# A change to a kernel

A Trainium2 kernel in raw Bass for eight cores. Each change is traced through the code before it is run; then its result is given, and at the end why.

## The inputs

The reference program's inputs, by name, type and shape, before any split over the cores:

~~~text
L0_attn_x: float32 [4, 4096, 2048]
L0_attn_Wq: float32 [2048, 2048]
L0_attn_bq: float32 [2048]
L0_attn_Wk: float32 [2048, 2048]
L0_attn_bk: float32 [2048]
L0_attn_Wv: float32 [2048, 2048]
L0_attn_bv: float32 [2048]
L0_attn_Wo: float32 [2048, 2048]
L0_attn_bo: float32 [2048]
L0_ffn_ln_w: float32 [2048]
L0_ffn_ln_b: float32 [2048]
L0_ffn_W1: float32 [8192, 2048]
L0_ffn_b1: float32 [8192]
L0_ffn_W2: float32 [2048, 8192]
L0_ffn_b2: float32 [2048]
~~~

## The kernel

This version passes the check below. Parts that the changes do not touch are left out, as marked.

~~~python
import math
import numpy as np
import concourse.bass as bass
import concourse.mybir as mybir
F32 = mybir.dt.float32
BF16 = mybir.dt.bfloat16
I32 = mybir.dt.int32
I16 = mybir.dt.int16
I8 = mybir.dt.int8
AF = mybir.ActivationFunctionType
ALU = mybir.AluOpType
AX = mybir.AxisListType
B, S, E, H, D = 4, 4096, 2048, 16, 128
F1 = 8192
T = 2048
KT = E // 128
INVSQ = 1.0 / math.sqrt(D)
EPS = 1e-5
QCLAMP = 2.0 ** -40
EXPMASK = 0x7F800000
INVBASE = 254 << 23
EXPMASK16 = 0x7F80
INVBASE16 = 254 << 7
MAGIC = 12582912.0
RSQ_SEED = 0x5F3759DF
SQ_SEED = 0x1FBD1DF5
GUARD = 1.06
UNITS = ([("V", 0, 0), ("V", 1, 0), ("K", 0, 0), ("Q", 0, 0), ("V", 2, 0), ("K", 1, 0), ("Q", 1, 0),
          ("K", 2, 0), ("Q", 2, 0), ("K", 3, 0), ("Q", 3, 0), ("V", 3, 0)]
         + [("V", 0, 1), ("K", 0, 1), ("K", 1, 1), ("V", 1, 1), ("K", 2, 1), ("K", 3, 1), ("V", 2, 1), ("V", 3, 1)])
PERIODS = [(u, b) for b in range(4) for u in (0, 1)]
for _u in range(2, len(UNITS)):
    PERIODS += [(_u, b) for b in (range(4) if UNITS[_u][2] == 0 else range(4, 8))]
NP_ = len(PERIODS)
NE = 4 * NP_
USLOT = [0, 1, 2] + [k % 2 for k in range(len(UNITS) - 3)]
UUSE = [sum(1 for w in range(u) if USLOT[w] == USLOT[u]) for u in range(len(UNITS))]
ULAST = [max(p for p in range(NP_) if PERIODS[p][0] == u) for u in range(len(UNITS))]
NQ = 128
def period_of(kind, g, b):
    u = UNITS.index((kind, g, 0 if b < 4 else 1))
    return PERIODS.index((u, b))
def pe_order():
    first = [[p for p, (u, b) in enumerate(PERIODS) if u == w] for w in range(len(UNITS))]
    slots = []
    slots += [(first[1][0], s) for s in range(4)]
    for b in (1, 2):
        slots += [(first[u][b], s) for u in (0, 1) for s in (1, 3)]
    slots += [(p, s) for p in first[4] for s in (1, 3)]
    slots += [(first[11][0], 3)] + [(p, s) for p in first[11][1:] + first[12][:1] for s in (1, 3)][:7]
    tiles = {x: 4 + k for k, x in enumerate(slots)}
    due = None
    for p, (u, b) in enumerate(PERIODS):
        for s in range(4):
            if p == 0:
                yield ("T", s)
            yield ("E", 4 * p + s)
            if s == 1 and due is not None:
                yield ("N", due)
                due = None
            if (p, s) in tiles:
                yield ("T", tiles[p, s])
        if UNITS[u][0] != "V":
            due = p
ORDER = list(pe_order())
QAFTER = {}
def _spread():
    slack, done = 0.0, 0
    first = 4 * ULAST[2] + 3
    for n, (what, i) in enumerate(ORDER):
        if what == "E":
            slack += 3.5 - (0.0 if UNITS[PERIODS[i // 4][0]][0] == "V" else 2.4)
            if i < first:
                slack = 0.0
        elif what == "T":
            slack -= 5.0
        elif what == "N":
            slack -= 0.7
        if slack >= 9.3:
            QAFTER[n] = 1
            done += 1
            slack -= 9.3
    return done
QA = _spread()
NC_, ND_ = 16, (8, 5, 3)
NB_ = NQ - QA - NC_ - sum(ND_)
QB = QA + NB_
assert QB % 2 == 0 and QB >= 64
VW = 130
XSLOT = [i % 4 if i < 16 else i % 2 for i in range(32)]
XUSE = [sum(1 for w in range(i) if XSLOT[w] == XSLOT[i]) for i in range(32)]
XPREV = [max([w for w in range(i) if XSLOT[w] == XSLOT[i]], default=None) for i in range(32)]
XLOADS = {j: [i for i in range(32) if XPREV[i] is not None and XPREV[i] - 1 == j] for j in range(-1, 32)}
LASTQ = max(u for u in range(12) if UNITS[u][0] != "V")
def b_chunk(gq):
    return (gq + 1) * NB_ // 64 > gq * NB_ // 64
F1_ORDER = [("F1", 0, 0), ("F1", 0, 1), ("F1", 1, 0), ("F2", 0), ("F1", 1, 1), ("F1", 2, 0), ("F2", 1),
            ("F1", 2, 1), ("F1", 3, 0), ("F2", 2), ("F1", 3, 1), ("F2", 3)]
HALVES = [x[1:] for x in F1_ORDER if x[0] == "F1"]
F2_PARTS = [[(16 * t + e, a) for e in range(16) for a in range(2)] for t in range(3)]
F2_PARTS.append([(48 + 8 * g + e, a) for g in range(2) for a in range(2) for e in range(8)])
F2_SEQ = [x for part in F2_PARTS for x in part]
GSLOT = {(0, 0): 0, (0, 1): 1, (1, 0): 2, (1, 1): 0, (2, 0): 1, (2, 1): 2, (3, 0): 0, (3, 1): 1}
def build():
    nc = bass.Bass("TRN2", target_bir_lowering=False)
    sems = {}
    def sem(name):
        if name not in sems:
            sems[name] = nc.alloc_semaphore(name)
        return sems[name]
    def din(name, shape, dtype=F32):
        return nc.dram_tensor(name, shape, dtype, kind="ExternalInput").ap()
# ... lines 113 to 131 left out
    outT = nc.dram_tensor("outT", [KT, 128, T], F32, kind="ExternalOutput").ap()
    def dtmp(name, shape, dtype):
        return nc.dram_tensor(name, shape, dtype, kind="Internal").ap()
# ... lines 135 to 145 left out
    def const(name, shape, dtype):
        size = int(np.prod(shape[1:])) * (2 if dtype in (BF16, I16) else 4)
        t = nc.alloc_sbuf_tensor_at(name, shape, dtype, offset=top[0])
        top[0] += (size + 31) // 32 * 32
        return t
# ... lines 151 to 155 left out
    bo_s = const("bo_s", [128, KT], F32)
    b1_s = const("b1_s", [128, 64], F32)
    b2_s = const("b2_s", [128, KT], F32)
    boe = const("boe", [128, KT], F32)
# ... lines 160 to 172 left out
    KB = 1024
    def at(name, shape, dtype, kb):
        return nc.alloc_sbuf_tensor_at(name, shape, dtype, offset=R0 + int(kb * KB))
# ... lines 176 to 191 left out
    wos = [at("wo_a", [128, KT, 512], BF16, 64), at("wo_b", [128, KT, 512], BF16, 188)]
# ... lines 193 to 204 left out
    acs = at("acs", [128, 8, 512], F32, 80)
# ... lines 206 to 212 left out
    acl = at("acl", [128, 2, 512], F32, 190)
    h2 = at("h2", [128, 2, 512], BF16, 194)
    fo = at("fo", [128, 512], BF16, 196)
    ob = at("ob", [128, 3, 512], F32, 198)
    psum = nc.alloc_psum_tensor("psum", [128, 8, 512], F32)
    def bk(i):
        return psum[:, i, :]
    def av_part(s):
        return psum[:, 4 + 2 * s:6 + 2 * s, 0:2 * VW].rearrange("p b (j c) -> p b j c", c=VW)
    def at_part(s):
        return psum[:, 4 + 2 * s:6 + 2 * s, 384:512].bitcast(BF16)
    def ln_slot(i):
        return i if i < 16 else 16 + i % 2
    def tp_half(n):
        return psum[:, 5 + n % 2, :].bitcast(BF16)
    def v_evict_count(e):
        a = sum(1 for x in range(e + 1) if UNITS[PERIODS[x // 4][0]][0] == "V")
        return a, e + 1 - a
    EV = [v_evict_count(e) for e in range(NE)]
    def is_v(e):
        return UNITS[PERIODS[e // 4][0]][0] == "V"
    def wait_evicted(eng, e):
        if is_v(e):
            eng.wait_ge(sem("s_vev"), EV[e][0])
        else:
            eng.wait_ge(sem("v_rope"), EV[e][1])
    def wait_stored(eng, p):
        eng.wait_ge(sem(f"st_done{p % 2}"), 16 * (p // 2 + 1))
    NORMS = [i for what, i in ORDER if what == "N"]
    NCOL = {}
# ... lines 243 to 248 left out
    def bcast_mid(a2d, n, m):
        return bass.AP(a2d.tensor, a2d.offset, [a2d.ap[0], [0, n], [1, m]])
    def bcast_in(a2d, n, m):
        return bass.AP(a2d.tensor, a2d.offset, [a2d.ap[0], [1, n], [0, m]])
    def chunk_src(c):
        src = w1h if c < 64 else w2h
        c = c % 64
        return src[c // 2, :, (c % 2) * 2048:(c % 2 + 1) * 2048]
    NQK = sum(1 for e in range(NE) if not is_v(e))
    with nc.Block() as blk:
        @blk.gpsimd
        def _(g):
            g.memset(ones[:], 1.0).then_inc(sem("g_ones"), 1)
            g.dma_start(ident[:], eye).then_inc(sem("c_id"), 16)
            def load_unit(u):
                kind, grp, _ = UNITS[u]
                src = {"V": wv_u, "K": wk_u, "Q": wq_u}[kind]
                s = USLOT[u]
                for k4 in range(4):
                    g.dma_start(wsl[s][:, 4 * k4:4 * k4 + 4, :],
                                src[grp, :, k4 * 2048:(k4 + 1) * 2048]).then_inc(sem(f"w_ld{s}"), 16)
            load_unit(0)
            for dst, src, name in ((bq_s, bqT, "c_bq"), (bk_s, bkT, "c_bk"), (bv_s, bvT, "c_bv"),
                                   (bo_s, boT, "c_bo"), (b1_s, b1T, "c_b1"), (b2_s, b2T, "c_b2")):
                g.dma_start(dst[:], src).then_inc(sem(name), 16)
            g.wait_ge(sem("s_xn"), 1)
            load_unit(1)
            g.wait_ge(sem("s_xn"), 8)
            load_unit(2)
            g.dma_start(cosb[:], cosT[:, 0:T]).then_inc(sem("c_cos"), 16)
            g.dma_start(ssb[:], ssT[:, 0:T]).then_inc(sem("c_ss"), 16)
            def rope_sum(e, nr):
                p = e // 4
                g.wait_ge(sem("v_rope"), nr + 1)
                if e % 4 == 0 and p >= 2:
                    wait_stored(g, p - 2)
                g.tensor_tensor(stage[:, p % 2, e % 4, 0:512], t1[:, nr % 2, :], t2[:, nr % 2, :],
                                ALU.add).then_inc(sem("v_st"), 1)
            after = {}
            for u in range(3, len(UNITS)):
                prev = max(w for w in range(u) if USLOT[w] == USLOT[u])
                after.setdefault(4 * ULAST[prev] + 3, []).append(u)
            nr = 0
            for e in range(NE):
# ... lines 293 to 301 left out
                if e == 4 * ULAST[18] - 1:
# ... lines 303 to 308 left out
                    g.dma_start(nall[:].rearrange("p a b -> p (a b)"), nsrc).then_inc(sem("nm_ld"), 16)
            def load_wo(wu):
                for k4 in range(4):
                    g.dma_start(wos[wu % 2][:, 4 * k4:4 * k4 + 4, :],
                                wo_u[wu, :, k4 * 2048:(k4 + 1) * 2048]).then_inc(sem(f"wo_ld{wu % 2}"), 16)
            g.wait_ge(sem("t_e"), NE)
            load_wo(0)
            g.wait_ge(sem("v_prep"), 16)
            load_wo(1)
            def load_q(c):
                if c >= NQ:
                    return
                g.dma_start(qin[:, c % 2, :], chunk_src(c)).then_inc(sem(f"q_ldp{c % 2}"), 16)
            def after_q(c):
                g.wait_ge(sem("v_q"), c + 1)
                if c % 2 == 1:
                    et, gg = divmod(c // 2 - 32, 2)
                    g.dma_start(w2q[et, :, gg * 4096:(gg + 1) * 4096],
                                qout2[:].rearrange("p a b -> p (a b)")).then_inc(sem("q_st2"), 16)
                load_q(c + 2)
            for c in range(QB, NQ):
                if c == QB + 4:
                    g.wait_ge(sem("t_c"), 16)
                    load_wo(2)
                if c == QB + 8:
                    g.wait_ge(sem("t_c"), 32)
                    load_wo(3)
                after_q(c)
            g.wait_ge(sem("s_c"), 64)
            for r in range(64 + 1):
                if r < 64:
                    tb, et = r // 16, r % 16
                    tok = slice(tb * 512, (tb + 1) * 512)
                    if r == 0:
                        for p in range(8):
                            g.wait_ge(sem(f"ac_st{p}"), 16 * 8)
                        g.wait_ge(sem("xnt_st"), 16 * 4)
                    if r >= 2:
                        g.wait_ge(sem("v_out"), r - 1)
                    g.dma_start(xft[:, r % 2, :], xnT_h[et, :, tok]).then_inc(sem(f"xf_ld{r % 2}"), 16)
                    g.dma_start(acl[:, r % 2, :], acc_h[et, :, tok]).then_inc(sem(f"ac_ld{r % 2}"), 16)
                    if r >= 3:
                        g.wait_ge(sem(f"o_st{r % 3}"), 16 * (r // 3))
                    g.dma_start(ob[:, r % 3, :], xT[et, :, tok]).then_inc(sem(f"xo_ld{r % 3}"), 16)
                if r >= 1:
                    q = r - 1
                    g.wait_ge(sem("v_out"), q + 1)
                    g.dma_start(outT[q % 16, :, (q // 16) * 512:(q // 16 + 1) * 512],
                                ob[:, q % 3, :]).then_inc(sem(f"o_st{q % 3}"), 16)
            for p in range(3):
                g.wait_ge(sem(f"o_st{p}"), 16 * len(range(p, 64, 3)))
        @blk.sync
        def _(sy):
            def load_x(i):
                if XPREV[i] is not None:
                    sy.wait_ge(sem("s_xn"), XPREV[i] + 1)
                sy.dma_start(xb[XSLOT[i]][:], xs[i * 128:(i + 1) * 128, :]).then_inc(sem(f"x_ld{XSLOT[i]}"), 16)
            def load_q(c):
                if c >= QB + 2:
                    return
                if c < 2:
                    sy.wait_ge(sem("t_e"), 4 * ULAST[2] + 4)
                sy.dma_start(qin[:, c % 2, :], chunk_src(c)).then_inc(sem(f"q_ld{c % 2}"), 16)
            def after_q(c):
                sy.wait_ge(sem("v_q"), c + 1)
                if c % 2 == 1:
                    if c < 64:
                        pair = c // 2
                        for s in range(2):
                            dst = w1q[2 * pair + s].rearrange("(a b) x -> b a x", a=2)
                            src = qout[64 * s:64 * s + 64].rearrange("b (a x) o -> b a (x o)", a=2)
                            sy.dma_start(dst, src).then_inc(sem("q_st"), 16)
                    else:
                        et, gg = divmod(c // 2 - 32, 2)
                        sy.dma_start(w2q[et, :, gg * 4096:(gg + 1) * 4096],
                                     qout[:].rearrange("p a b -> p (a b)")).then_inc(sem("q_st"), 32)
                load_q(c + 2)
            def load_head(h):
                s = h % 2
                if h >= 2:
                    sy.wait_ge(sem("t_s"), 64 * (h - 1))
                grp = h // 4
                need = ([period_of("K", grp, b) for b in range(8)] + [period_of("Q", grp, b) for b in range(4)]
                        + [period_of("V", grp, b) for b in range(8)])
                for par in range(2):
                    wait_stored(sy, max(p for p in need if p % 2 == par))
                sy.dma_start(kts[s][:], k_t[h]).then_inc(sem(f"k_ld{s}"), 16)
                sy.dma_start(qts[s][:], q_t[h]).then_inc(sem(f"qh_ld{s}"), 16)
                if h >= 2:
                    sy.wait_ge(sem("t_p"), 64 * (h - 1))
                sy.dma_start(vhs[s][:].rearrange("p a b -> p (a b)"), v_h[h]).then_inc(sem(f"v_ld{s}"), 16)
            def load_head0():
                sy.wait_ge(sem("s_tp"), 64)
                load_head(0)
            for i in [0, 1, 2, 3] + XLOADS[-1]:
                load_x(i)
            c = 0
            for n, (what, i) in enumerate(ORDER):
                if what == "T":
                    for w in XLOADS[i]:
                        load_x(w)
                if what == "E" and i == 4 * ULAST[2] + 3:
                    load_q(0)
                    load_q(1)
                for _ in range(QAFTER.get(n, 0)):
                    after_q(c)
                    c += 1
                for b in range(4):
                    if what == "E" and i == 4 * ULAST[5 + b] + 3:
                        sy.wait_ge(sem("s_tp"), 8 * (b + 1))
                        sy.dma_start(xnT_h[:, :, b * 512:(b + 1) * 512].rearrange("a p t -> p a t"),
# ... lines 420 to 429 left out
            def load_p(m):
                if m >= 1:
                    sy.wait_ge(sem("v_hb"), m)
                sy.dma_start(hf32[:], xs[m * 128:(m + 1) * 128, :]).then_inc(sem("p_ld"), 16)
# ... lines 434 to 448 left out
            assert c == QB
            def load_xlt(tb, kt):
                if kt == 0 and tb >= 2:
                    sy.wait_ge(sem("t_f"), 64 * (tb - 1))
                sy.dma_start(xlt[tb % 2][:, kt, :],
                             xlq_h[tb * 512:(tb + 1) * 512, kt * 128:(kt + 1) * 128],
                             transpose=True).then_inc(sem(f"xl_ld{tb % 2}"), 16)
            def load_w1(f):
                t_, a = HALVES[f // 32]
                ot = a * 32 + f % 32
                if f >= 4:
                    sy.wait_ge(sem("t_f"), f - 3)
                sy.dma_start(w1t[:, f % 4].rearrange("p a b -> p (a b)"),
                             w1q[ot]).then_inc(sem(f"w1_ld{f % 4}"), 16)
            def load_w2(m):
                r, a = F2_SEQ[m]
                et = r % 16
                if m >= 4:
                    sy.wait_ge(sem("t_w2"), m - 3)
                sy.dma_start(w2t[:, m % 4].rearrange("p a b -> p (a b)"),
                             w2q[et, :, a * 4096:(a + 1) * 4096]).then_inc(sem(f"w2_ld{m % 4}"), 16)
            sy.wait_ge(sem("t_p"), 1024)
            sy.wait_ge(sem("v_av"), 64)
            sy.wait_ge(sem("xlq_st"), 16 * 16)
            for kt in range(KT):
                load_xlt(0, kt)
            sy.wait_ge(sem("q_st"), 32 * (QB // 2))
            for f in range(4):
                load_w1(f)
            f = m = 0
            for step in F1_ORDER:
# ... lines 480 to 486 left out
                else:
                    if step[1] == 0:
                        sy.wait_ge(sem("q_st2"), 16 * ((NQ - QB) // 2))
                    for k in range(32):
                        load_w2(m)
# ... lines 492 to 495 left out
        def _(t):
# ... lines 497 to 499 left out
            for what, i in ORDER:
                if what == "T":
                    t.wait_ge(sem("s_xn"), i + 1)
                    for hf in range(2):
                        if ntp >= 2:
                            t.wait_ge(sem("s_tp"), ntp - 1)
                        dst = tp_half(ntp)
                        for k in range(8):
                            col = (hf * 8 + k) * 128
                            mm = t.transpose(dst[:, k * 128:(k + 1) * 128], xnb[:, i % 2, col:col + 128], ident[:])
                        mm.then_inc(sem("t_tp"), 1)
                        ntp += 1
                elif what == "N":
                    k = NORMS.index(i)
                    t.wait_ge(sem("s_sq"), 4 * (k + 1))
                    if k >= 1:
                        t.wait_ge(sem("v_nm"), k)
                    for j in range(4):
                        mm = t.matmul(psum[32 * j:32 * j + 32, 7, :], ones[:, 0:32], sq[:, j, :], start=True, stop=True)
                    mm.then_inc(sem("t_n"), 1)
                else:
                    e = i
                    u, b = PERIODS[e // 4]
                    kind, grp, _ = UNITS[u]
                    s4 = e % 4
                    t.wait_ge(sem(f"w_ld{USLOT[u]}"), 64 * (UUSE[u] + 1))
                    t.wait_ge(sem("s_tp"), 2 * (4 * b + (s4 + 1 if kind == "V" else 4)))
                    if e >= 5:
                        wait_evicted(t, e - 5)
                    w = wsl[USLOT[u]]
                    for kt in range(KT):
                        if kind == "V":
                            mm = t.matmul(bk(e % 5), xnt[:, b % 6, kt, s4 * 128:(s4 + 1) * 128], w[:, kt, :],
                                          start=(kt == 0), stop=(kt == KT - 1))
                        else:
                            mm = t.matmul(bk(e % 5), w[:, kt, s4 * 128:(s4 + 1) * 128], xnt[:, b % 6, kt, :],
                                          start=(kt == 0), stop=(kt == KT - 1))
                    mm.then_inc(sem("t_e"), 1)
            for e in range(NE - 5, NE):
                wait_evicted(t, e)
            def back(gq):
                t.wait_ge(sem("v_an"), gq + 1)
                for j in range(4):
                    mm = t.transpose(at_part(gq % 2)[:, j // 2, (j % 2) * 128:(j % 2 + 1) * 128],
                                     an[:, gq % 2, j, :], ident[:])
                mm.then_inc(sem("t_at"), 1)
            for gp in range(1024 + 2):
                if gp < 1024:
# ... lines 548 to 553 left out
                    for k in range(2):
                        kc = 2 * i + k
                        mm = t.matmul(bk(2 * (gp % 2) + k), kts[h % 2][:, kc * 128:(kc + 1) * 128],
                                      qts[h % 2][:, qb * 512:(qb + 1) * 512], start=True, stop=True)
                    mm.then_inc(sem("t_s"), 1)
                if gp >= 2:
                    gv = gp - 2
                    gq, h, i = gv // 16, gv // 64, gv % 16
                    if gv % 64 == 0:
                        t.wait_ge(sem(f"v_ld{h % 2}"), 16 * (h // 2 + 1))
                    if i == 0 and gq >= 2:
                        t.wait_ge(sem("v_av"), gq - 1)
                    t.wait_ge(sem("s_p"), gv + 1)
                    out = av_part(gq % 2)
                    for k in range(2):
                        kc = 2 * i + k
                        for j in range(4):
                            mm = t.matmul(out[:, j // 2, j % 2, 0:D + 1],
                                          pt[:, gv % 6, k * 512 + j * 128:k * 512 + (j + 1) * 128],
                                          vhs[h % 2][:, kc, 0:D + 1],
                                          start=(kc == 0 and j % 2 == 0), stop=(kc == 31 and j % 2 == 1))
                    mm.then_inc(sem("t_p"), 1)
                    if i == 11 and gq >= 1:
                        back(gq - 1)
            def bias_part(wu):
                if wu == 0:
                    t.wait_ge(sem("c_bv"), 16)
                if wu < 2:
                    t.wait_ge(sem("v_av"), 64)
                else:
                    t.wait_ge(sem("v_boe"), wu - 1)
                for e4 in range(4):
                    for kt in range(KT):
                        mm = t.matmul(psum[:, 6 + wu % 2, e4:e4 + 1], wos[wu % 2][:, kt, e4 * 128:(e4 + 1) * 128],
                                      bv_s[:, kt:kt + 1], start=(kt == 0), stop=(kt == KT - 1))
                mm.then_inc(sem("t_bv"), 1)
            for wu in range(4):
                t.wait_ge(sem(f"wo_ld{wu % 2}"), 64 * (wu // 2 + 1))
                w = wos[wu % 2]
                if wu > 0:
                    bias_part(wu)
                for tb in range(4):
                    for e4 in range(4):
                        n = wu * 16 + tb * 4 + e4
                        if n < 4:
                            t.wait_ge(sem("s_p"), 1024)
                        elif n < 6:
                            t.wait_ge(sem("v_av"), 63)
                        if wu == 0:
                            t.wait_ge(sem("v_av"), 61 + tb)
                        if n >= 6:
                            t.wait_ge(sem("s_c"), n - 5)
                        for kt in range(KT):
                            mm = t.matmul(bk(n % 6), w[:, kt, e4 * 128:(e4 + 1) * 128],
                                          av[:, kt, tb * 512:(tb + 1) * 512],
                                          start=(kt == 0), stop=(kt == KT - 1))
                        mm.then_inc(sem("t_c"), 1)
                        if n == 1:
                            back(63)
                        if n == 3:
                            bias_part(0)
            RING = [6, 7, 4, 5, 0, 1, 2, 3]
            ev = []
            f = m = 0
            def wait_bank(n):
                if n < 2:
                    t.wait_ge(sem("v_boe"), 3 + n)
                elif n < 8:
                    t.wait_ge(sem("s_c"), 59 + n - 2)
                else:
                    kind, k = ev[n - 8]
                    t.wait_ge(sem("s_e1" if kind == "F1" else "s_e2"), k + 1)
            for step in F1_ORDER:
                if step[0] == "F1":
                    tb = step[1]
                    t.wait_ge(sem(f"xl_ld{tb % 2}"), 256 * (tb // 2 + 1))
                    for _ in range(32):
                        n = len(ev)
                        wait_bank(n)
                        t.wait_ge(sem(f"w1_ld{f % 4}"), 16 * (f // 4 + 1))
                        for kt in range(KT):
                            mm = t.matmul(bk(RING[n % 8]), w1t[:, f % 4, kt, :], xlt[tb % 2][:, kt, :],
                                          start=(kt == 0), stop=(kt == KT - 1))
                        mm.then_inc(sem("t_f"), 1)
                        ev.append(("F1", f))
                        f += 1
                else:
                    tb = step[1]
                    first = len(ev)
                    for r, a in F2_PARTS[tb]:
# ... lines 644 to 649 left out
                        for k in range(32):
                            mm = t.matmul(bk(RING[n % 8]), w2t[:, m % 4, k, :], gsl[GSLOT[(tb, a)]][:, k, :],
                                          start=(a == 0 and k == 0), stop=(a == 1 and k == 31))
                        mm.then_inc(sem("t_w2"), 1)
                        m += 1
        @blk.scalar
        def _(sc):
            def normalize(i):
                sc.wait_ge(sem("v_ln"), i + 1)
                if i >= 2:
                    sc.wait_ge(sem("t_tp"), 2 * (i - 1))
                sc.activation(xnb[:, i % 2, :], xb[XSLOT[i]][:], AF.Identity,
                              bias=stt[:, ln_slot(i), 5:6], scale=stt[:, ln_slot(i), 4:5]).then_inc(sem("s_xn"), 1)
            def square(e, k):
                if k == 0:
                    sc.wait_ge(sem("c_bq"), 16)
                    sc.wait_ge(sem("c_bk"), 16)
                sc.wait_ge(sem("t_e"), e + 1)
                if k % 4 == 0 and k >= 4:
                    sc.wait_ge(sem("t_n"), k // 4)
                kind, grp, _ = UNITS[PERIODS[e // 4][0]]
                h = 4 * grp + e % 4
                sc.activation(sq[:, k % 4, :], bk(e % 5), AF.Square,
                              bias=(bk_s if kind == "K" else bq_s)[:, h:h + 1]).then_inc(sem("s_sq"), 1)
            def store_kq(p):
                kind, grp, _ = UNITS[PERIODS[p][0]]
                b = PERIODS[p][1]
                sc.wait_ge(sem("v_st"), EV[4 * p + 3][1])
                dst = (k_t if kind == "K" else q_t)[4 * grp:4 * grp + 4, :, b * 512:(b + 1) * 512]
                sc.dma_start(dst.rearrange("h d t -> d h t"),
                             stage[:, p % 2, :, 0:512]).then_inc(sem(f"st_done{p % 2}"), 16)
# ... lines 681 to 683 left out
            for what, i in ORDER:
                if what == "T":
                    b = i // 4
                    for hf in range(2):
# ... lines 688 to 692 left out
                        sc.activation(xnt[:, b % 6, 8 * hf:8 * hf + 8, (i % 4) * 128:(i % 4 + 1) * 128],
                                      tp_half(ntp).rearrange("p (a c) -> p a c", c=128),
                                      AF.Copy).then_inc(sem("s_tp"), 1)
                        ntp += 1
                    if i + 1 < 32:
                        normalize(i + 1)
                elif what == "E":
                    e = i
                    if is_v(e):
# ... lines 702 to 705 left out
                        if e % 4 == 0 and (p < 2 or UNITS[PERIODS[p - 2][0]][0] != "V"):
                            if p == 0:
                                sc.wait_ge(sem("g_ones"), 1)
                            sc.activation(stage[:, p % 2].rearrange("p a (j c) -> p a j c", c=VW)[:, :, :, D:VW],
                                          ones[:, 0:32].rearrange("p (a j c) -> p a j c", a=4, j=4),
                                          AF.Copy).then_inc(sem("s_on"), 1)
                            non += 1
                            sc.wait_ge(sem("s_on"), non)
                        sc.activation(stage[:, p % 2, :, (e % 4) * VW:(e % 4) * VW + D],
                                      bk(e % 5).rearrange("p (a d) -> p a d", d=128),
                                      AF.Copy).then_inc(sem("s_vev"), 1)
                        nv += 1
                        if e % 4 == 3:
# ... lines 719 to 726 left out
                    if e % 4 == 2 and held is not None:
                        store_kq(held)
                        held = None
                    if e % 4 == 3 and not is_v(e):
                        held = e // 4
            assert held is None
            sc.wait_ge(sem("v_cn"), 1)
            for gp in range(1024):
                h = gp // 64
                sc.wait_ge(sem("t_s"), gp + 1)
                if gp >= 6:
                    sc.wait_ge(sem("t_p"), gp - 5)
                sc.activation(pt[:, gp % 6, :], psum[:, 2 * (gp % 2):2 * (gp % 2) + 2, :].rearrange("p a b -> p (a b)"),
                              AF.Exp, bias=cneg[:, h:h + 1], scale=INVSQ).then_inc(sem("s_p"), 1)
            for n in range(64):
                wu, tb, e4 = n // 16, (n // 4) % 4, n % 4
                et = wu * 4 + e4
                if n % 16 == 0:
                    sc.wait_ge(sem("v_boe"), wu + 1)
                sc.wait_ge(sem("t_c"), n + 1)
                if n >= 8:
                    sc.wait_ge(sem(f"ac_st{n % 8}"), 16 * (n // 8))
                sc.activation(acs[:, n % 8, :], bk(n % 6), AF.Identity, bias=boe[:, et:et + 1]).then_inc(sem("s_c"), 1)
                sc.wait_ge(sem("s_c"), n + 1)
                sc.dma_start(acc_h[et, :, tb * 512:(tb + 1) * 512],
                             acs[:, n % 8, :]).then_inc(sem(f"ac_st{n % 8}"), 16)
            RING = [6, 7, 4, 5, 0, 1, 2, 3]
            sc.wait_ge(sem("c_b1"), 16)
            sc.wait_ge(sem("c_b2"), 16)
            n = f = r = 0
            for step in F1_ORDER:
                if step[0] == "F1":
                    half = step[1:]
                    hidx = HALVES.index(half)
                    gs = gsl[GSLOT[half]]
                    before = [x for x in HALVES[:hidx] if GSLOT[x] == GSLOT[half]]
                    for j in range(32):
                        pr = (f // 2) % 2
                        sc.wait_ge(sem("t_f"), f + 1)
                        ot = half[1] * 32 + j
                        sc.activation(g1[:, pr, f % 2, :], bk(RING[n % 8]), AF.Identity,
                                      bias=b1_s[:, ot:ot + 1]).then_inc(sem("s_e1"), 1)
                        f += 1
                        n += 1
# ... lines 771 to 780 left out
                else:
                    for et in range(16):
# ... lines 783 to 785 left out
                        sc.activation(h2[:, r % 2, :], bk(RING[n % 8]), AF.Identity,
                                      bias=b2_s[:, et:et + 1]).then_inc(sem("s_e2"), 1)
                        r += 1
                        n += 1
        @blk.vector
        def _(v):
            own = [0]
            def mark(ins):
                ins.then_inc(sem("v_own"), 1)
                own[0] += 1
            def mine():
                v.wait_ge(sem("v_own"), own[0])
# ... lines 798 to 813 left out
            def stats(x, k, w):
                for j in range(4):
                    ins = v.bn_stats(bst[:, k, j, :], x[:, j * 512:(j + 1) * 512])
                mark(ins)
                mine()
                mark(v.bn_aggr(stt[:, w, 0:2], bst[:, k].rearrange("p a b -> p (a b)")))
                mine()
                rstd(stt[:, w], stt[:, w, 1:2])
            def layernorm(i):
                w = ln_slot(i)
                v.wait_ge(sem(f"x_ld{XSLOT[i]}"), 16 * (XUSE[i] + 1))
                if i >= 2:
                    v.wait_ge(sem("s_xn"), i - 1)
                stats(xb[XSLOT[i]], i % 2, w)
                v.scalar_tensor_tensor(stt[:, w, 5:6], stt[:, w, 0:1], -1.0, stt[:, w, 4:5],
                                       ALU.mult, ALU.mult).then_inc(sem("v_ln"), 1)
            def quant(c):
                k = c % 2
                x = qin[:, k, :]
                x3 = x.rearrange("p (j o) -> p j o", o=64)
                if c < QB + 2:
                    v.wait_ge(sem(f"q_ld{k}"), 16 * (c // 2 + 1))
                else:
                    v.wait_ge(sem(f"q_ldp{k}"), 16 * ((c - QB - 2) // 2 + 1))
                mark(v.tensor_reduce(qam[:], x.rearrange("p (j o) -> p o j", o=64), AX.X, ALU.max,
                                     apply_absolute_value=True))
                mine()
                mark(v.tensor_single_scalar(qsc[:].bitcast(I32), qam[:].bitcast(I32), EXPMASK, ALU.bitwise_and))
                mine()
                mark(v.tensor_scalar(qsc[:], qsc[:], QCLAMP, 2.0 ** -6, ALU.max, ALU.mult))
                mine()
                mark(v.tensor_scalar(qiv[:].bitcast(I32), qsc[:].bitcast(I32), -1, INVBASE, ALU.mult, ALU.add))
                mine()
                x8 = qin[:, k, 0:512].bitcast(I8).rearrange("p (j o) -> p j o", o=64)
                mark(v.tensor_tensor(x8, x3, bcast_mid(qiv[:], 32, 64), ALU.mult))
                mine()
                if c < QB:
                    dst = qout
                    if k == 0 and c >= 2:
                        v.wait_ge(sem("q_st"), 32 * (c // 2))
                else:
                    dst = qout2
                    if k == 0 and c >= QB + 2:
                        v.wait_ge(sem("q_st2"), 16 * ((c - QB) // 2))
                v.tensor_tensor(dst[:, :, k * 64:(k + 1) * 64], x8, bcast_mid(qsc[:], 32, 64),
                                ALU.mult).then_inc(sem("v_q"), 1)
            def rope_products(e, nr):
# ... lines 861 to 880 left out
                v.scalar_tensor_tensor(t2[64:128, k, :], psum[0:64, e % 5, :], bias[0:64, h:h + 1],
                                       ssb[0:64, cols], ALU.add, ALU.mult).then_inc(sem("v_rope"), 1)
            def guard():
                v.wait_ge(sem("nm_ld"), 16)
# ... lines 885 to 900 left out
            for n, (what, i) in enumerate(ORDER):
# ... lines 902 to 907 left out
                elif what == "N":
                    k = NORMS.index(i)
                    v.wait_ge(sem("t_n"), k + 1)
                    col = NCOL[i]
                    v.tensor_reduce(nmax[:, col:col + 1], bk(7), AX.X, ALU.max).then_inc(sem("v_nm"), 1)
                for _ in range(QAFTER.get(n, 0)):
                    quant(c)
                    c += 1
                if what == "E" and i == 4 * ULAST[18] + 3:
                    guard()
            def prep(m, part):
                w = 16 + m % 2
                hb3 = hb[:].rearrange("p (j b) -> p j b", b=64)
                if part == 0:
                    v.wait_ge(sem("p_ld"), 16 * (m + 1))
                    mine()
                    mark(v.tensor_scalar(xp[:], hf32[:], stt[:, m, 4:5], stt[:, m, 5:6], ALU.mult, ALU.add))
                    mine()
                    stats(xp, m % 2, w)
                    mark(v.scalar_tensor_tensor(stt[:, w, 5:6], stt[:, w, 0:1], -1.0, stt[:, w, 4:5],
                                                ALU.mult, ALU.mult))
                elif part == 1:
                    if m == 0:
                        v.wait_ge(sem("c_lnw"), 16)
                        v.wait_ge(sem("c_lnb"), 16)
                    mine()
                    mark(v.tensor_scalar(hf32[:], xp[:], stt[:, w, 4:5], stt[:, w, 5:6], ALU.mult, ALU.add))
                    mine()
                    mark(v.tensor_tensor(hf32[:], hf32[:], lnw[:], ALU.mult))
                elif part == 2:
                    mine()
                    v.tensor_tensor(hb[:], hf32[:], lnb[:], ALU.add).then_inc(sem("v_hb"), 1)
                    v.wait_ge(sem("v_hb"), m + 1)
                    mark(v.tensor_reduce(pam[:, 0:64], hb[:].rearrange("p (j b) -> p b j", b=64), AX.X, ALU.max,
                                         apply_absolute_value=True))
                else:
                    mine()
                    mark(v.tensor_single_scalar(psc[:, 0:64].bitcast(I16), pam[:, 0:64].bitcast(I16), EXPMASK16,
                                                ALU.bitwise_and))
                    mine()
                    mark(v.tensor_scalar(psc[:, 0:64], psc[:, 0:64], QCLAMP, 2.0 ** -6, ALU.max, ALU.mult))
                    mine()
                    mark(v.tensor_scalar(piv[:, 0:64].bitcast(I16), psc[:, 0:64].bitcast(I16), -1, INVBASE16,
                                         ALU.mult, ALU.add))
                    mine()
                    mark(v.tensor_tensor(hb3, hb3, bcast_mid(piv[:, 0:64], 32, 64), ALU.mult))
                    mine()
                    mark(v.tensor_scalar(hb[:], hb[:], MAGIC, MAGIC, ALU.add, ALU.subtract))
                    mine()
                    mark(v.tensor_scalar(hb[:], hb[:], 127.0, None, ALU.min))
                    mine()
                    if m >= 1:
                        v.wait_ge(sem("xlq_st"), 16 * m)
                    v.tensor_tensor(xq[:].rearrange("p (j b) -> p j b", b=64), hb3,
                                    bcast_mid(psc[:, 0:64], 32, 64), ALU.mult).then_inc(sem("v_prep"), 1)
            def normalize(gq):
                s = gq % 2
                v.wait_ge(sem("t_p"), 16 * (gq + 1))
                got = av_part(s)
                r4 = rec[:, s, :].rearrange("p (b j) -> p b j", b=2)
                mark(v.reciprocal(r4, got[:, :, :, D]))
                mine()
                if gq >= 2:
                    v.wait_ge(sem("t_at"), gq - 1)
                rb = bass.AP(r4.tensor, r4.offset, [r4.ap[0], [2, 2], [1, 2], [0, D]])
                v.tensor_tensor(an[:, s].rearrange("p (b j) d -> p b j d", b=2), got[:, :, :, 0:D], rb,
                                ALU.mult).then_inc(sem("v_an"), 1)
            def keep(gq):
                h, qb = gq // 4, gq % 4
                v.wait_ge(sem("t_at"), gq + 1)
                v.tensor_copy(av[:, h, qb * 512:(qb + 1) * 512].rearrange("p (b q) -> p b q", b=2),
                              at_part(gq % 2)).then_inc(sem("v_av"), 1)
            for gq in range(64):
                if b_chunk(gq):
                    quant(c)
                    c += 1
                if gq >= 1:
                    keep(gq - 1)
                prep(gq // 4, gq % 4)
                normalize(gq)
            keep(63)
            assert c == QB
            v.wait_ge(sem("c_bo"), 16)
            for wu in range(4):
                v.wait_ge(sem("t_bv"), wu + 1)
                v.tensor_tensor(boe[:, wu * 4:wu * 4 + 4], psum[:, 6 + wu % 2, 0:4], bo_s[:, wu * 4:wu * 4 + 4],
                                ALU.add).then_inc(sem("v_boe"), 1)
                for _ in range(NC_ // 4):
                    quant(c)
                    c += 1
            def gquant(hidx, quarter):
                x = gsl[GSLOT[HALVES[hidx]]][:, :, quarter * 128:(quarter + 1) * 128]
                if quarter == 0:
                    v.wait_ge(sem("s_g"), 16 * (hidx + 1))
                mark(v.tensor_single_scalar(gtmp[:].bitcast(I16), x.bitcast(I16), 0x7FFF, ALU.bitwise_and))
                for half in (16, 8, 4, 2):
                    mine()
                    mark(v.tensor_tensor(gtmp[:, 0:half, :], gtmp[:, 0:half, :], gtmp[:, half:2 * half, :], ALU.max))
                mine()
                mark(v.tensor_tensor(pam[:], gtmp[:, 0, :], gtmp[:, 1, :], ALU.max))
                mine()
                mark(v.tensor_single_scalar(psc[:].bitcast(I16), pam[:].bitcast(I16), EXPMASK16, ALU.bitwise_and))
                mine()
                mark(v.tensor_scalar(psc[:], psc[:], QCLAMP, 2.0 ** -6, ALU.max, ALU.mult))
                mine()
                mark(v.tensor_scalar(piv[:].bitcast(I16), psc[:].bitcast(I16), -1, INVBASE16, ALU.mult, ALU.add))
                mine()
                mark(v.tensor_tensor(x, x, bcast_mid(piv[:], 32, 128), ALU.mult))
                mine()
                mark(v.tensor_scalar(x, x, MAGIC, MAGIC, ALU.add, ALU.subtract))
                mine()
                mark(v.tensor_scalar(x, x, 127.0, None, ALU.min))
                mine()
                v.tensor_tensor(x, x, bcast_mid(psc[:], 32, 128), ALU.mult).then_inc(sem("v_gq"), 1)
            def epilogue(r):
                v.wait_ge(sem(f"ac_ld{r % 2}"), 16 * (r // 2 + 1))
                v.wait_ge(sem(f"xo_ld{r % 3}"), 16 * (r // 3 + 1))
                mark(v.tensor_tensor(ob[:, r % 3, :], ob[:, r % 3, :], acl[:, r % 2, :], ALU.add))
                v.wait_ge(sem("s_e2"), r + 1)
                v.wait_ge(sem(f"xf_ld{r % 2}"), 16 * (r // 2 + 1))
                if r >= 1:
                    v.wait_ge(sem("v_out"), r)
                mark(v.tensor_tensor(fo[:], xft[:, r % 2, :], h2[:, r % 2, :], ALU.add))
                mine()
                v.tensor_tensor(ob[:, r % 3, :], fo[:], ob[:, r % 3, :], ALU.add).then_inc(sem("v_out"), 1)
            waiting = []
            hidx = r = 0
            for step in F1_ORDER:
                if step[0] == "F1":
                    for x in waiting:
                        gquant(*x)
                    if hidx < len(ND_):
                        for _ in range(ND_[hidx]):
                            quant(c)
                            c += 1
                    waiting = [(hidx, q) for q in range(4)]
                    hidx += 1
                else:
                    need = max(HALVES.index((step[1], a)) for a in range(2))
                    while waiting and waiting[0][0] <= need:
                        gquant(*waiting.pop(0))
                    for et in range(16):
# ... lines 1050 to 1054 left out
PERM = np.arange(E).reshape(64, 2, 16).transpose(2, 1, 0).reshape(-1)
_ROPE_BASE = 10000.0
def _rope_tables():
    inv_freq = 1.0 / _ROPE_BASE ** (np.arange(0, D, 2, dtype=np.float32) / D)
    pos = np.arange(S, dtype=np.float32)
    freqs = np.outer(pos, inv_freq)
    emb = np.concatenate([freqs, freqs], axis=-1)
    cos = np.cos(emb).astype(np.float32)
    sin = np.sin(emb).astype(np.float32)
    ss = np.concatenate([sin[:, :64], -sin[:, 64:]], axis=1)
    return cos, ss
def _units(w):
    return np.ascontiguousarray(w.T.reshape(KT, 128, 4, 512).transpose(2, 1, 0, 3).reshape(4, 128, KT * 512))
def _cols(b):
    return np.ascontiguousarray(b.reshape(-1, 128).T)
def _stage(inputs, core, shared, cos, ss):
    b, h = core // 2, core % 2
    x = inputs["L0_attn_x"]
    perm = np.concatenate([np.arange(h * T, (h + 1) * T), np.arange((1 - h) * T, (2 - h) * T)])
    d = dict(shared)
    d["xs"] = np.ascontiguousarray(x[b][perm][:, PERM])
    d["xT"] = np.ascontiguousarray(x[b, h * T:(h + 1) * T][:, PERM].T.reshape(KT, 128, T))
    d["cosT"] = np.ascontiguousarray(cos[perm].T)
    d["ssT"] = np.ascontiguousarray(ss[perm].T)
    return d
# ... lines 1080 to 1113 left out
~~~

## The check

Each version is built for the chip and then run in the instruction-level simulator with its race detector on. The run must end, and the outputs must be finite and agree with the reference within bounds. A version can fail by a data race, a semaphore race, a deadlock, NaN or inf, wrong values, a read of memory that it has not written, or a refusal by the build. The simulator fills memory that was never written with NaN and refuses most reads of bytes that still belong to an earlier tile.

## Change 1, to the kernel above

~~~diff
--- before.py
+++ after.py
@@ -28,7 +28,7 @@
 UNITS = ([("V", 0, 0), ("V", 1, 0), ("K", 0, 0), ("Q", 0, 0), ("V", 2, 0), ("K", 1, 0), ("Q", 1, 0),
           ("K", 2, 0), ("Q", 2, 0), ("K", 3, 0), ("Q", 3, 0), ("V", 3, 0)]
          + [("V", 0, 1), ("K", 0, 1), ("K", 1, 1), ("V", 1, 1), ("K", 2, 1), ("K", 3, 1), ("V", 2, 1), ("V", 3, 1)])
-PERIODS = [(u, b) for b in range(4) for u in (0, 1)]
+PERIODS = [(0, 0), (0, 1), (1, 0), (1, 1), (0, 2), (1, 2), (0, 3), (1, 3)]
 for _u in range(2, len(UNITS)):
     PERIODS += [(_u, b) for b in (range(4) if UNITS[_u][2] == 0 else range(4, 8))]
 NP_ = len(PERIODS)
@@ -42,18 +42,19 @@
     return PERIODS.index((u, b))
 def pe_order():
     first = [[p for p, (u, b) in enumerate(PERIODS) if u == w] for w in range(len(UNITS))]
-    slots = []
-    slots += [(first[1][0], s) for s in range(4)]
-    for b in (1, 2):
-        slots += [(first[u][b], s) for u in (0, 1) for s in (1, 3)]
-    slots += [(p, s) for p in first[4] for s in (1, 3)]
-    slots += [(first[11][0], 3)] + [(p, s) for p in first[11][1:] + first[12][:1] for s in (1, 3)][:7]
-    tiles = {x: 4 + k for k, x in enumerate(slots)}
+    slots = [(first[1][b], s) for b in (0, 1) for s in (1, 3)]
+    slots += [(first[u][2], s) for u in (0, 1) for s in (1, 3)]
+    slots += [(first[u][b], 3) for u in (2, 3) for b in (1, 3)]
+    slots += [(p, 3) for p in first[4]]
+    slots += [(p, 3) for p in first[11]]
+    slots += [(first[12][0], 3), (first[12][1], 2), (first[12][2], 0), (first[12][2], 3)]
+    tiles = {x: 8 + k for k, x in enumerate(slots)}
     due = None
+    yield ("T", 0)
     for p, (u, b) in enumerate(PERIODS):
         for s in range(4):
-            if p == 0:
-                yield ("T", s)
+            if 4 * p + s + 1 < 8:
+                yield ("T", 4 * p + s + 1)
             yield ("E", 4 * p + s)
             if s == 1 and due is not None:
                 yield ("N", due)
@@ -82,10 +83,12 @@
             slack -= 9.3
     return done
 QA = _spread()
-NC_, ND_ = 16, (8, 5, 3)
+NC_, ND_ = 8, (8, 5, 5)
 NB_ = NQ - QA - NC_ - sum(ND_)
 QB = QA + NB_
 assert QB % 2 == 0 and QB >= 64
+CRING = [0, 1, 2, 3, 4, 5, 7]
+RING = [1, 2, 3, 4, 5, 7, 0, 6]
 VW = 130
 XSLOT = [i % 4 if i < 16 else i % 2 for i in range(32)]
 XUSE = [sum(1 for w in range(i) if XSLOT[w] == XSLOT[i]) for i in range(32)]
@@ -271,9 +274,9 @@
             for dst, src, name in ((bq_s, bqT, "c_bq"), (bk_s, bkT, "c_bk"), (bv_s, bvT, "c_bv"),
                                    (bo_s, boT, "c_bo"), (b1_s, b1T, "c_b1"), (b2_s, b2T, "c_b2")):
                 g.dma_start(dst[:], src).then_inc(sem(name), 16)
-            g.wait_ge(sem("s_xn"), 1)
+            g.wait_ge(sem("s_xn"), 4)
             load_unit(1)
-            g.wait_ge(sem("s_xn"), 8)
+            g.wait_ge(sem("s_xn"), 10)
             load_unit(2)
             g.dma_start(cosb[:], cosT[:, 0:T]).then_inc(sem("c_cos"), 16)
             g.dma_start(ssb[:], ssT[:, 0:T]).then_inc(sem("c_ss"), 16)
@@ -327,10 +330,10 @@
                                 qout2[:].rearrange("p a b -> p (a b)")).then_inc(sem("q_st2"), 16)
                 load_q(c + 2)
             for c in range(QB, NQ):
-                if c == QB + 4:
+                if c == QB + NC_ // 4:
                     g.wait_ge(sem("t_c"), 16)
                     load_wo(2)
-                if c == QB + 8:
+                if c == QB + NC_ // 2:
                     g.wait_ge(sem("t_c"), 32)
                     load_wo(3)
                 after_q(c)
@@ -400,7 +403,10 @@
             def load_head0():
                 sy.wait_ge(sem("s_tp"), 64)
                 load_head(0)
-            for i in [0, 1, 2, 3] + XLOADS[-1]:
+            load_x(0)
+            load_x(1)
+            sy.wait_ge(sem("w_ld0"), 32)
+            for i in [2, 3] + XLOADS[-1]:
                 load_x(i)
             c = 0
             for n, (what, i) in enumerate(ORDER):
@@ -578,13 +584,10 @@
             def bias_part(wu):
                 if wu == 0:
                     t.wait_ge(sem("c_bv"), 16)
-                if wu < 2:
                     t.wait_ge(sem("v_av"), 64)
-                else:
-                    t.wait_ge(sem("v_boe"), wu - 1)
                 for e4 in range(4):
                     for kt in range(KT):
-                        mm = t.matmul(psum[:, 6 + wu % 2, e4:e4 + 1], wos[wu % 2][:, kt, e4 * 128:(e4 + 1) * 128],
+                        mm = t.matmul(psum[:, 6, 4 * wu + e4:4 * wu + e4 + 1], wos[wu % 2][:, kt, e4 * 128:(e4 + 1) * 128],
                                       bv_s[:, kt:kt + 1], start=(kt == 0), stop=(kt == KT - 1))
                 mm.then_inc(sem("t_bv"), 1)
             for wu in range(4):
@@ -597,14 +600,14 @@
                         n = wu * 16 + tb * 4 + e4
                         if n < 4:
                             t.wait_ge(sem("s_p"), 1024)
-                        elif n < 6:
-                            t.wait_ge(sem("v_av"), 63)
+                        elif n < 7:
+                            t.wait_ge(sem("v_av"), 63 + n // 6)
                         if wu == 0:
                             t.wait_ge(sem("v_av"), 61 + tb)
-                        if n >= 6:
-                            t.wait_ge(sem("s_c"), n - 5)
+                        if n >= 7:
+                            t.wait_ge(sem("s_c"), n - 6)
                         for kt in range(KT):
-                            mm = t.matmul(bk(n % 6), w[:, kt, e4 * 128:(e4 + 1) * 128],
+                            mm = t.matmul(bk(CRING[n % 7]), w[:, kt, e4 * 128:(e4 + 1) * 128],
                                           av[:, kt, tb * 512:(tb + 1) * 512],
                                           start=(kt == 0), stop=(kt == KT - 1))
                         mm.then_inc(sem("t_c"), 1)
@@ -612,14 +615,13 @@
                             back(63)
                         if n == 3:
                             bias_part(0)
-            RING = [6, 7, 4, 5, 0, 1, 2, 3]
             ev = []
             f = m = 0
             def wait_bank(n):
-                if n < 2:
-                    t.wait_ge(sem("v_boe"), 3 + n)
+                if n < 7:
+                    t.wait_ge(sem("s_c"), max(k for k in range(64) if CRING[k % 7] == RING[n]) + 1)
                 elif n < 8:
-                    t.wait_ge(sem("s_c"), 59 + n - 2)
+                    t.wait_ge(sem("v_boe"), 1)
                 else:
                     kind, k = ev[n - 8]
                     t.wait_ge(sem("s_e1" if kind == "F1" else "s_e2"), k + 1)
@@ -741,16 +743,13 @@
             for n in range(64):
                 wu, tb, e4 = n // 16, (n // 4) % 4, n % 4
                 et = wu * 4 + e4
-                if n % 16 == 0:
-                    sc.wait_ge(sem("v_boe"), wu + 1)
                 sc.wait_ge(sem("t_c"), n + 1)
                 if n >= 8:
                     sc.wait_ge(sem(f"ac_st{n % 8}"), 16 * (n // 8))
-                sc.activation(acs[:, n % 8, :], bk(n % 6), AF.Identity, bias=boe[:, et:et + 1]).then_inc(sem("s_c"), 1)
+                sc.activation(acs[:, n % 8, :], bk(CRING[n % 7]), AF.Copy).then_inc(sem("s_c"), 1)
                 sc.wait_ge(sem("s_c"), n + 1)
                 sc.dma_start(acc_h[et, :, tb * 512:(tb + 1) * 512],
                              acs[:, n % 8, :]).then_inc(sem(f"ac_st{n % 8}"), 16)
-            RING = [6, 7, 4, 5, 0, 1, 2, 3]
             sc.wait_ge(sem("c_b1"), 16)
             sc.wait_ge(sem("c_b2"), 16)
             n = f = r = 0
@@ -983,15 +982,19 @@
                     c += 1
                 if gq >= 1:
                     keep(gq - 1)
-                prep(gq // 4, gq % 4)
-                normalize(gq)
+                if gq == 0:
+                    normalize(0)
+                    prep(0, 0)
+                else:
+                    prep(gq // 4, gq % 4)
+                    normalize(gq)
             keep(63)
             assert c == QB
-            v.wait_ge(sem("c_bo"), 16)
             for wu in range(4):
-                v.wait_ge(sem("t_bv"), wu + 1)
-                v.tensor_tensor(boe[:, wu * 4:wu * 4 + 4], psum[:, 6 + wu % 2, 0:4], bo_s[:, wu * 4:wu * 4 + 4],
-                                ALU.add).then_inc(sem("v_boe"), 1)
+                if wu == 3:
+                    v.wait_ge(sem("c_bo"), 16)
+                    v.wait_ge(sem("t_bv"), 4)
+                    v.tensor_tensor(boe[:], psum[:, 6, 0:16], bo_s[:], ALU.add).then_inc(sem("v_boe"), 1)
                 for _ in range(NC_ // 4):
                     quant(c)
                     c += 1
@@ -1020,9 +1023,12 @@
                 mine()
                 v.tensor_tensor(x, x, bcast_mid(psc[:], 32, 128), ALU.mult).then_inc(sem("v_gq"), 1)
             def epilogue(r):
+                if r == 0:
+                    v.wait_ge(sem("v_boe"), 1)
                 v.wait_ge(sem(f"ac_ld{r % 2}"), 16 * (r // 2 + 1))
                 v.wait_ge(sem(f"xo_ld{r % 3}"), 16 * (r // 3 + 1))
-                mark(v.tensor_tensor(ob[:, r % 3, :], ob[:, r % 3, :], acl[:, r % 2, :], ALU.add))
+                mark(v.scalar_tensor_tensor(ob[:, r % 3, :], acl[:, r % 2, :], boe[:, r % 16:r % 16 + 1],
+                                            ob[:, r % 3, :], ALU.add, ALU.add))
                 v.wait_ge(sem("s_e2"), r + 1)
                 v.wait_ge(sem(f"xf_ld{r % 2}"), 16 * (r // 2 + 1))
                 if r >= 1:
~~~

### Trace

1. Hunks in order.
 - PERIODS 0–7 are reordered.
 - `pe_order` gives new places to most of T0–T31.
 - NC_ 16→8, ND_ (8,5,3)→(8,5,5); CRING (7 banks) and RING become module names.
 - gpsimd: `s_xn` thresholds 1→4 and 8→10; `load_wo(2)` and `load_wo(3)` move to QB+2 and QB+4.
 - sync: a wait on `w_ld0` ≥ 32 between `load_x(1)` and `load_x(2)`.
 - tensor: `bias_part` writes bank 6, columns 4wu..4wu+3; C uses 7 banks; `wait_bank` is rewritten.
 - scalar: C eviction becomes Copy without `boe`.
 - vector: `normalize(0)` precedes `prep(0, 0)`; one `boe` add at wu 3; the epilogue adds `boe`.

2. Tile order. T0, T1, E0, T2, E1, T3, E2, T4, E3, T5, E4, T6, E5, T7, E6, E7. The slots list has 4+4+4+4+4+4 = 24 entries, so T8..T31. E4 is (0,1), s4=0, and needs tile 4, issued before E3. T8–T11 sit in periods 2 and 3; period 4, (0,2), needs 8–11. T12–T15 sit in 4 and 5; period 6 needs 12–15. T31 follows slot 3 of `first[12][2]`, and b=7 starts one period later. All tiles precede their readers.

3. Does xnt reuse survive? T24 (b=6, slot 0) comes after slot 3 of unit 11's b=0, the last user of block 0. T28 (b=7, slot 1) comes after unit 11's b=1. The scalar waits there (lines 688–692) are left out; the tensor order is sound.

4. Does the quantization count still close? `_spread` from E47: six V units give 336, eleven K/Q units 193.6, E47 1.1; 45 N cost 31.5; T17–T31 cost 75. The total is 424.2, and 424.2/9.3 = 45.6, so QA = 45. The last units only raise slack, apart from N, so 45 stands. NB_ = 128−45−8−18 = 57, within one chunk per gq, and QB = 102 is even. `assert c == QB` holds on the vector side. Of the 26 remaining chunks, 8 run in C and 18 in the F1 halves, before F2.

5. Start-up cycles. gpsimd waits `s_xn` ≥ 4 before unit 1; normalize(3) follows T2, which needs only E0 and unit 0. `s_xn` ≥ 10 needs normalize(9) after T8, in period 2, which needs unit 1 alone. Unit 2 is first used in period 8. No cycle there.

6. The new sync wait: `sy.wait_ge(sem("w_ld0"), 32)`. The increments are in `load_unit(0)`: four `g.dma_start(...).then_inc(sem(f"w_ld{s}"), 16)`, issued back to back, with nothing between them. The final value is 64. Which two DMAs meet 32? The Trainium skill's DMA page states that a DMA's semaphore counts up to 16 engines finishing independently, and that with DMAs in flight sharing a semaphore a threshold can be filled by a later DMA's early completions. So 32 can be met by quarters 0 and 1, by 0 and 2, or by fractions of all four. Nothing orders quarters 2 and 3 after this wait.

7. Does another line make that harmless? The wait guards no bytes: sync then issues `load_x(2)` into its own xb slot, so no data is read early. The tensor engine's wait is 64*(use+1), the full count, and unit 3's load comes long after. Yet the semaphore wait itself stays ambiguous. Other printed DMA waits use complete counts: `wo_ld` 64, `xl_ld` 256, one semaphore per x slot, one per constant, `q_st` 32 per pair after which the producer waits. `st_done` increments of one parity are serialized through stage reuse. This 32 of 64 is an exception. It cannot hang, since load_unit(0) has no wait.

8. C banks. n=0..3 use banks 0–3 after `s_p` 1024. n=4,5 use banks 4,5 after `v_av` 63, that is keep(62). n=6 uses bank 7 and waits 63+6//6 = 64; back(63) was issued after n=1, so keep(63) can finish. n=7 reuses bank 0 and waits `s_c` 1. At n=63, bank 0, it waits `s_c` 57; n=56 was the previous user. Closed.

9. Bank 6. Bias groups run one after another, in disjoint columns. A `start` clears bits, not data, as the PSUM page of the Trainium skill states, so earlier columns survive. The vector engine reads all 16 after `t_bv` 4, and F1's eighth group waits `v_boe` 1 before writing bank 6. `bias_part(3)` needs `load_wo(3)`, which needs `t_c` 32 and v_q up to QB+4; the vector engine supplies those chunks at wu 0 and 1. C no longer waits for `v_boe`, so there is no cycle.

10. `wait_bank`: RING[0..6] = 1,2,3,4,5,7,0. The last C users are n=57..62 and 63, so waits are 58..63 and 64. Correct.

11. Removing scalar's wait on `v_boe` also drops its order after keep(63). acs at 80 KB is now first written after `t_c` 1 alone, which implies `s_p` 1024 and `v_av` ≥ 62. The neighbours' addresses are left out, so whether acs shares bytes with a late prep buffer is open; nothing is rested on it.

12. Epilogue: (acl + boe[:, r%16]) + ob; r%16 is et, boe is fp32 [128,1], and r=0 waits `v_boe` 1. The bias is added once, since Copy dropped it. Legal operands, same values.

13. `normalize(0)` first: it waits `t_p` 16 and writes rec and an; `prep(0, 0)` begins with its own `p_ld` wait and `mine()`. No dependence between them is printed.

14. Weighing: counts, banks, values and cycles close. What remains is step 6, a threshold that different increments of four unordered DMAs can meet, present on every schedule at the start. Because it protects no data, a detector that treats one queue's completions as ordered would let it through. The forecast is a semaphore race on `w_ld0`, with moderate confidence.

Verdict before the run: it fails with a semaphore race (chance of passing: 33 in 100).

### Result

The version failed with a semaphore race.

~~~text
SemaphoreRace: SP (I-1212) waits for semaphore $102 w_ld0 >= 32, which can be met by Pool (I-120) (incremented it to 16), Pool (I-121) (incremented it to 32) and also by Pool (I-122) (incremented it to 48), Pool (I-123) (incremented it to 64): on hardware the wait may pass after either.
~~~

## Trying a fix

Step 6 found this fault. SP (I-1212) is the added `sy.wait_ge(sem("w_ld0"), 32)`; Pool (I-120) to (I-123), reaching 16, 32, 48 and 64, are the four DMAs of `load_unit(0)`. The wait must count all four, as the tensor engine's wait already does.

~~~diff
--- before.py
+++ after.py
@@ -406,5 +406,5 @@
             load_x(0)
             load_x(1)
-            sy.wait_ge(sem("w_ld0"), 32)
+            sy.wait_ge(sem("w_ld0"), 64)
             for i in [2, 3] + XLOADS[-1]:
                 load_x(i)
~~~

At 64 all four increments are counted. Unit 3's load into slot 0 comes after matmuls that themselves waited for 64, so its increments are ordered later. `load_unit(0)` needs no x tile, and tiles 0 and 1 are loaded first, so no cycle forms. The later x loads stay held back. The main risk is a fault hidden so far, such as `acs` sharing bytes with a preparation buffer now that scalar no longer waits for `v_boe`. Chance of passing: 66 in 100.

The patched version passed the check.

The pass confirms that the full count ends the ambiguity; the patched version was not run on a chip. The patch orders more than needed: `load_x(2)` and later loads now also wait for quarters 2 and 3, so the change's pacing after half of unit 0 is given up. "The wait must count all four" is true only while they share `w_ld0`. The forecast on unit 3 rests partly on left-out lines 293 to 301. No other printed place needs mending.

## Why change 1 failed

The deciding rule is in the Trainium skill's DMA page: with several DMAs in flight on one semaphore, a partial threshold does not say which of them have landed. Each printed wait on this semaphore before the change is at the full sum for its use. Among DMAs' increments, one that a wait does not count is safe only if it is ordered after the wait or after the increments that the wait counted, and quarters 2 and 3 are ordered after neither.

On a chip, from the code, the faulty wait only paces the loads of x: SP reads none of unit 0's weights after it, and the tensor engine still waits for 64. An early pass would spoil no bytes, so only the checker objects.

The trace in hindsight. The forecast was right. Step 6 decided it, and step 7 rightly found no data behind the wait. One clause of step 6 is false: "The final value is 64". That is the value after unit 0 only. Slot 0 also serves units 3, 5, ..., 19, ten units in all, so `w_ld0` ends at 640. The fault does not depend on this.

Recounts of steps 2, 4, 8, 9 and 10 hold, among them 424.2, QA = 45, NB_ = 57, QB = 102 and `wait_bank` 58 to 64.

Step 11 left open `acs` against late neighbours, and step 3 left the scalar waits unread; the patched version keeps both and passes, which settles them for the simulator, not for the chip.

To carry over. For a wait on a semaphore that several DMAs share, check that every increment it does not count is ordered after the wait or after the increments that it counts. Where DMAs are in flight together, with no such order, the threshold must be their full sum, or the part to be waited for needs a semaphore of its own, even when the wait only paces other loads.
